# Moving the spread of the routing weights, and the turn that feeds it, within the tensor engine's expert pipeline

A Trainium2 kernel in raw Bass, reviewed for correctness before it was run.

## The reference

~~~python
import numpy as np
import jax
import jax.numpy as jnp
def _softmax(x, axis=-1):
    return jax.nn.softmax(x, axis=axis)
def _gelu(x):
    return jax.nn.gelu(x, approximate=True)
def _silu(x):
    return jax.nn.silu(x)
def _sigmoid(x):
    return jax.nn.sigmoid(x)
def _layernorm(x, axis=-1, eps=1e-05):
    m = jnp.mean(x, axis=axis, keepdims=True)
    v = jnp.var(x, axis=axis, keepdims=True)
    return (x - m) / jnp.sqrt(v + eps)
def _scatter_add(tgt, idx, src, axis=0):
    return tgt.at[idx].add(src)
def _segment_sum(src, seg, n):
    return jax.ops.segment_sum(src, seg, n)
kernel_name = 'mk_xattn_ffn_d1_seqx_r8_72af74'
def setup_inputs(seed: int=0):
    np.random.seed(seed)
    _w = jnp.asarray
    def _rec_inputs():
        import jax
        import jax.numpy as jnp
        _rk = jax.random.key(seed)
        x = -9.806e-05 + 1 * jax.random.normal(jax.random.fold_in(_rk, 1), (4, 512, 128), jnp.float32)
        _lenS = 512 - jax.random.randint(jax.random.fold_in(_rk, 7), (4,), 0, max(1, 512 // 4) + 1, jnp.int32)
        _lenS2 = 77 - jax.random.randint(jax.random.fold_in(_rk, 8), (4,), 0, max(1, 77 // 4) + 1, jnp.int32)
        _ctx_1024P = jax.random.normal(jax.random.fold_in(_rk, 11), (4, 16, 128), jnp.float32)
        _ctx_1024c = jax.random.dirichlet(jax.random.fold_in(_rk, 511), 0.3 * jnp.ones((16,), jnp.float32), (4, 77))
        _ctx_1024t = jnp.einsum('bsk,bkd->bsd', _ctx_1024c, _ctx_1024P)
        _ctx_1024t = _ctx_1024t * jax.lax.rsqrt(jnp.mean(jnp.square(_ctx_1024t)) + 1e-12) * 0.953939
        ctx_1024 = -1.52775e-05 + 0.999936 * (_ctx_1024t + 0.3 * jax.random.normal(jax.random.fold_in(_rk, 611), (4, 77, 128), jnp.float32))
        return (x, ctx_1024)
    x, ctx_1024 = _rec_inputs()
    def _L0_xattn_setup():
        import jax, jax.numpy as jnp
        import numpy as np
        D = 128
        NUM_ITERS = 3
        EPS = 1e-06
        SCALE = D ** (-0.5)
        def rmsnorm(x, w, eps=EPS):
            return x * jax.lax.rsqrt(jnp.mean(x * x, axis=-1, keepdims=True) + eps) * w
        def gru_cell(x, h, wih, whh, bih, bhh):
            gx = x @ wih.T + bih
            gh = h @ whh.T + bhh
            xr, xz, xn = jnp.split(gx, 3, axis=-1)
            hr, hz, hn = jnp.split(gh, 3, axis=-1)
            r = jax.nn.sigmoid(xr + hr)
            z = jax.nn.sigmoid(xz + hz)
            n = jnp.tanh(xn + r * hn)
            return (1.0 - z) * n + z * h
        key = jax.random.key(seed)
        ks = jax.random.split(key, 8)
        B, K, M, d = (8, 64, 512, D)
        w_std = d ** (-0.5)
        return {'slots': jax.random.normal(ks[0], (B, K, d), jnp.float32), 'P': jax.random.normal(ks[1], (B, M, d), jnp.float32), 'Wq': jax.random.normal(ks[2], (d, d), jnp.float32) * w_std, 'Wk': jax.random.normal(ks[3], (d, d), jnp.float32) * w_std, 'Wv': jax.random.normal(ks[4], (d, d), jnp.float32) * w_std, 'gru_wih': jax.random.normal(ks[5], (3 * d, d), jnp.float32) * w_std, 'gru_whh': jax.random.normal(ks[6], (3 * d, d), jnp.float32) * w_std, 'gru_bih': jnp.zeros((3 * d,), jnp.float32), 'gru_bhh': jnp.zeros((3 * d,), jnp.float32), 'slot_norm_w': jnp.ones((d,), jnp.float32), 'input_norm_w': jnp.ones((d,), jnp.float32)}
    _L0_xattn_all = _L0_xattn_setup()
    _L0_xattn_in = {k: v for k, v in _L0_xattn_all.items() if k in ('Wq', 'Wk', 'Wv', 'gru_wih', 'gru_whh', 'gru_bih', 'gru_bhh', 'slot_norm_w', 'input_norm_w')}
    del _L0_xattn_all
    def _L0_ffn_setup():
        import jax, jax.numpy as jnp
        import numpy as np
        TOP_K = 2
        def _gelu(x):
            return jax.nn.gelu(x, approximate=False)
        key = jax.random.key(seed)
        ks = jax.random.split(key, 6)
        B, S, D, F, E = (2, 256, 128, 256, 8)
        sc_g = 1.0 / np.sqrt(D)
        def xav(k, shape, fan_in, fan_out):
            lim = np.sqrt(6.0 / (fan_in + fan_out))
            return jax.random.uniform(k, shape, jnp.float32, -lim, lim)
        return {'x': jax.random.normal(ks[0], (B, S, D), jnp.float32), 'Wg': xav(ks[1], (D, E), D, E), 'Wu': xav(ks[2], (E, D, F), D, F), 'Wd': xav(ks[3], (E, F, D), F, D), 'W1': xav(ks[4], (D, F), D, F), 'W2': xav(ks[5], (F, D), F, D)}
    _L0_ffn_all = _L0_ffn_setup()
    _L0_ffn_in = {k: v for k, v in _L0_ffn_all.items() if k in ('Wg', 'Wu', 'Wd', 'W1', 'W2')}
    del _L0_ffn_all
    return {'x': x, 'ctx_1024': ctx_1024, 'L0_xattn_Wq': _L0_xattn_in['Wq'], 'L0_xattn_Wk': _L0_xattn_in['Wk'], 'L0_xattn_Wv': _L0_xattn_in['Wv'], 'L0_xattn_gru_wih': _L0_xattn_in['gru_wih'], 'L0_xattn_gru_whh': _L0_xattn_in['gru_whh'], 'L0_xattn_gru_bih': _L0_xattn_in['gru_bih'], 'L0_xattn_gru_bhh': _L0_xattn_in['gru_bhh'], 'L0_xattn_slot_norm_w': _L0_xattn_in['slot_norm_w'], 'L0_xattn_input_norm_w': _L0_xattn_in['input_norm_w'], 'L0_ffn_Wg': _L0_ffn_in['Wg'], 'L0_ffn_Wu': _L0_ffn_in['Wu'], 'L0_ffn_Wd': _L0_ffn_in['Wd'], 'L0_ffn_W1': _L0_ffn_in['W1'], 'L0_ffn_W2': _L0_ffn_in['W2']}
def reference(x, ctx_1024, L0_xattn_Wq, L0_xattn_Wk, L0_xattn_Wv, L0_xattn_gru_wih, L0_xattn_gru_whh, L0_xattn_gru_bih, L0_xattn_gru_bhh, L0_xattn_slot_norm_w, L0_xattn_input_norm_w, L0_ffn_Wg, L0_ffn_Wu, L0_ffn_Wd, L0_ffn_W1, L0_ffn_W2):
    import jax
    import jax.numpy as jnp
    def _L0_xattn_ref(slots, P, Wq, Wk, Wv, gru_wih, gru_whh, gru_bih, gru_bhh, slot_norm_w, input_norm_w):
        import jax, jax.numpy as jnp
        import numpy as np
        D = 128
        NUM_ITERS = 3
        EPS = 1e-06
        SCALE = D ** (-0.5)
        def rmsnorm(x, w, eps=EPS):
            return x * jax.lax.rsqrt(jnp.mean(x * x, axis=-1, keepdims=True) + eps) * w
        def gru_cell(x, h, wih, whh, bih, bhh):
            gx = x @ wih.T + bih
            gh = h @ whh.T + bhh
            xr, xz, xn = jnp.split(gx, 3, axis=-1)
            hr, hz, hn = jnp.split(gh, 3, axis=-1)
            r = jax.nn.sigmoid(xr + hr)
            z = jax.nn.sigmoid(xz + hz)
            n = jnp.tanh(xn + r * hn)
            return (1.0 - z) * n + z * h
        Pn = rmsnorm(P, input_norm_w)
        k_proj = Pn @ Wk.T
        v_proj = Pn @ Wv.T
        for _ in range(NUM_ITERS):
            sn = rmsnorm(slots, slot_norm_w)
            q_proj = sn @ Wq.T
            scores = jnp.einsum('bkd,bmd->bkm', q_proj, k_proj) * SCALE
            attn = jax.nn.softmax(scores, axis=-2)
            attn = attn / (jnp.sum(attn, axis=-1, keepdims=True) + EPS)
            updates = jnp.einsum('bkm,bmd->bkd', attn, v_proj)
            slots = gru_cell(updates, slots, gru_wih, gru_whh, gru_bih, gru_bhh)
        return slots
    def _L0_ffn_ref(x, Wg, Wu, Wd, W1, W2):
        import jax, jax.numpy as jnp
        import numpy as np
        TOP_K = 2
        def _gelu(x):
            return jax.nn.gelu(x, approximate=False)
        B, S, D = x.shape
        E = Wu.shape[0]
        T = B * S
        xt = x.reshape(T, D)
        probs = jax.nn.softmax(xt @ Wg, axis=-1)
        topv, topi = jax.lax.top_k(probs, TOP_K)
        topv = topv / jnp.sum(topv, axis=-1, keepdims=True)
        cw = jnp.zeros((T, E), x.dtype).at[jnp.arange(T)[:, None], topi].set(topv)
        h = _gelu(jnp.einsum('td,edf->tef', xt, Wu))
        y = jnp.einsum('tef,efd->ted', h, Wd)
        moe = jnp.einsum('ted,te->td', y, cw)
        shared = _gelu(xt @ W1) @ W2
        return (shared + moe).reshape(B, S, D)
    x = x + _L0_xattn_ref(_layernorm(x, axis=-1), ctx_1024, L0_xattn_Wq, L0_xattn_Wk, L0_xattn_Wv, L0_xattn_gru_wih, L0_xattn_gru_whh, L0_xattn_gru_bih, L0_xattn_gru_bhh, L0_xattn_slot_norm_w, L0_xattn_input_norm_w)
    x = x + _L0_ffn_ref(_layernorm(x, axis=-1), L0_ffn_Wg, L0_ffn_Wu, L0_ffn_Wd, L0_ffn_W1, L0_ffn_W2)
    return x
_drawn_inputs = setup_inputs
def setup_inputs(seed=0):
    import zlib
    import numpy as np
    out = dict(_drawn_inputs(seed))
    spreads = {'L0_xattn_gru_bih': (0.0, 0.1),
     'L0_xattn_gru_bhh': (0.0, 0.1),
     'L0_xattn_slot_norm_w': (1.0, 0.2),
     'L0_xattn_input_norm_w': (1.0, 0.2)}
    factors = {}
    for name, (base, spread) in spreads.items():
        noise = np.random.default_rng([zlib.crc32(name.encode()), seed]).standard_normal(out[name].shape)
        drawn = base * np.exp(spread * noise) if base else spread * noise
        out[name] = jnp.asarray(drawn.astype(out[name].dtype))
    for name, factor in factors.items():
        out[name] = (out[name] * factor).astype(out[name].dtype)
    return out
~~~

## The kernel before

This version passed the check below.

Parts that the change does not touch are left out, as marked.

~~~python
import concourse.bass as bass
from concourse import mybir
from contextlib import ExitStack
def slot_attention_moe_kernel(nc: bass.Bass, x, ctx_in, Wq, Wk, Wv, Wih, Whh, bih, bhh,
                              slot_w, input_w, Wg, Wu, Wd, W1, W2, out):
    fp32 = mybir.dt.float32
    f32r = mybir.dt.float32r
    ALU = mybir.AluOpType
    ACT = mybir.ActivationFunctionType
    AX = mybir.AxisListType
    B, S, D = x.shape
    M = ctx_in.shape[1]
    E, _, F = Wu.shape
    P = 128
    NT = S // P
    ROUNDS = 3
    STEPS = ROUNDS * B
    LAST = STEPS - B
    SCALE = float(D) ** -0.5
    RMS_EPS, SUM_EPS, LN_EPS = 1e-6, 1e-6, 1e-5
    FH = F // P
    NF = (E + 1) * FH
    NX = E * FH
    GATES = 3 * D
    NQ = 2 * NT
    WCOLS = 2 * NF * P
    WPART = WCOLS // LAST
    ROUTE = 9
    LAG = 4
    UPR, GR, HLR = 3, 3, 6
    VLOW = [0, 1, 4, 8, 12, 16]
    GLOW = [f for f in range(NF) if f not in VLOW]
    ctx = ExitStack()
    with ctx:
        def sb(name, shape, dt=fp32):
            return ctx.enter_context(nc.sbuf_tensor(name, shape, dt))
        def sem(name):
            return ctx.enter_context(nc.semaphore(name))
# ... lines 39 to 130 left out
        bank = [ctx.enter_context(nc.psum_tensor(f"bank{i}", [P, S], fp32)) for i in range(8)]
        SMALL, SCORE, RMSB, SUMB, RB, ZB, HNB, XNB = bank
        VALS = [bank[4], bank[5], bank[7], bank[4]]
        T, MID, Y = bank[1], bank[2], bank[7]
        UP = [bank[0], bank[3], bank[4]]
        CB = [bank[5], bank[6]]
# ... lines 137 to 174 left out
        def _(sp):
# ... lines 176 to 181 left out
            for b in range(1, B):
                sp.dma_start(x_tok[:, b * NT:(b + 1) * NT, :], x_v[:, b * NT:(b + 1) * NT, :]).then_inc(in_x[b], 16)
            sp.dma_start(w_up[:, 0:FH, :], W1.rearrange("d (h f) -> d h f", f=P)).then_inc(in_ffn, 16)
            sp.dma_start(w_ffn[:, FH * P:NF * P].rearrange("d (e f) -> d e f", e=E),
                         Wu.rearrange("e d f -> d e f")).then_inc(in_ffn, 16)
            sp.dma_start(w_down[:, 0:FH, :], W2.rearrange("(h f) d -> f h d", f=P)).then_inc(in_ffn, 16)
            sp.dma_start(w_down[:, FH:NF, :], Wd.rearrange("e (h f) d -> f (e h) d", f=P)).then_inc(in_ffn, 16)
            sp.dma_start(wg_sb[:], Wg).then_inc(in_wg, 16)
            for c in range(B):
# ... lines 191 to 194 left out
        def _(pool):
# ... lines 196 to 213 left out
            def body(k, b, lo):
                on = lambda first, last: lo is None or first <= lo <= last
                if on(-2, STEPS - 3):
                    pool.wait_ge(rms_arg, k + 3)
# ... lines 218 to 250 left out
            def chunk(c, static):
                for f in GLOW:
                    if f == 6 and static == 0:
                        difference(STEPS - 1)
                    if f == 5 and static != B - 1:
                        ln_pow(B + c + 1, 0)
                    pool.wait_ge(g_hi_ready, NF * c + f + 1)
# ... lines 258 to 264 left out
        def _(act):
# ... lines 266 to 294 left out
            def body(k, b, lo, fill=lambda: None):
                on = lambda first, last: lo is None or first <= lo <= last
                if on(0, STEPS - 1):
                    act.wait_ge(attn_ready, k + 1)
# ... lines 299 to 370 left out
            def hidden_high(c, f, wrapped):
                if f >= FH:
                    act.wait_ge(scaled, NX * c + f - FH + 1)
                if f >= HLR or wrapped:
                    act.wait_ge(down_done, NF * c + f - HLR + 1)
                if f == 0 and not wrapped:
                    act.wait_ge(xn_done, STEPS)
                src = gc if f >= FH else g
                nc.scalar.activation(g_hi[:, f % HLR, :], src[:, f % GR, :], ACT.Copy).then_inc(g_hi_ready, 1)
            def copy_y(c):
                act.wait_ge(down_done, NF * (c + 1))
                nc.scalar.activation(y_t, Y[:], ACT.Copy).then_inc(y_copied, 1)
            def chunk(c, static):
                for f in range(NF):
                    if f == 3 and static == 0:
                        gap(0)
                        candidate(STEPS - 1, (STEPS - 1) % 2)
                    if f == LAG and static != 0:
                        copy_y(c - 1)
                    if f == 9 and static != B - 1:
                        expert_input(c + 1)
                    if f == 15 and static != B - 1:
                        gap(c + 1)
                    if GR <= f < GR + FH:
                        act.wait_ge(v_lo_ready, len(VLOW) * c + f - GR + 1)
                    act.wait_ge(up_done, NF * c + f + 1)
# ... lines 397 to 408 left out
        def _(dve):
# ... lines 410 to 434 left out
            def normalise(n, slot, b, turned):
                dve.wait_ge(ln_rstd, n + 1)
                if turned is not None:
                    dve.wait_ge(ln_turned, turned)
                for j in range(NT):
# ... lines 440 to 477 left out
            def new_slots(s, b):
                dve.wait_ge(zd_ready, s + 1)
                nc.vector.scalar_tensor_tensor(h_t[:, b, :], zd[:], 0.5, nn[:, b % 2, :],
                                               ALU.mult, ALU.add).then_inc(h_ready, 1)
            def weights_low(s, p, first):
                dve.wait_ge(attn_hi_ready, s + 1)
                if first:
                    dve.wait_ge(pads_zeroed, 3)
                nc.vector.tensor_tensor(attn_lo[0:M, p, :], attn[:], attn_hi[0:M, p, :].bitcast(fp32),
# ... lines 487 to 494 left out
            def body(k, b, lo, fills=()):
                on = lambda first, last: lo is None or first <= lo <= last
                fill = lambda i: fills[i]() if i < len(fills) and fills[i] else None
                if on(0, STEPS - 1):
                    dve.wait_ge(sum_spread, k + 1)
# ... lines 500 to 627 left out
            def sum_of_two(b):
# ... lines 629 to 636 left out
                nc.vector.scalar_tensor_tensor(arg[:], pair[:].unsqueeze(2).broadcast_to([P, NT, E]), -0.5, lg[:],
                                               ALU.mult, ALU.add).then_inc(gap_arg, 1)
            def weigh_experts(b, first):
                dve.wait_ge(gap_ready, b + 1)
                nc.vector.scalar_tensor_tensor(cw[:], tgap[:], 1.0, half_top[:], ALU.add, ALU.mult).then_inc(cw_chain, 1)
                dve.wait_ge(cw_chain, 2 * b + 1)
                if not first:
                    dve.wait_ge(cw_turned, b)
                nc.vector.tensor_copy(cw_hl[:, :, 0, :], cw[:]).then_inc(cw_chain, 1)
# ... lines 646 to 674 left out
            def low_half(c, f):
                dve.wait_ge(g_hi_ready, NF * c + f + 1)
                src = gc if f >= FH else g
                nc.vector.tensor_tensor(g_lo[:, f % HLR, :], src[:, f % GR, :], g_hi[:, f % HLR, :].bitcast(fp32),
                                        ALU.subtract).then_inc(v_lo_ready, 1)
            def between(c, f, static):
                if static != 0 and f == 8:
                    store(c - 1)
                if static == 0:
# ... lines 684 to 697 left out
                n = B + c + 1
                if static != 0 and (f == 0 or f == 1):
                    if f == 0:
                        dve.wait_ge(x1_ready, B)
# ... lines 702 to 719 left out
            def chunk(c, static):
                for f in range(NF):
                    if f >= FH:
                        e = (f - FH) // FH
                        if f == 2 and static != B - 1:
                            dve.wait_ge(ln_stats, NT * (B + c + 2))
                        if f % FH == 0:
                            dve.wait_ge(cw_spread, E * c + e + 1)
                        if f < FH + GR:
                            if static != 0:
                                prior = NF - GR + f % GR
                                if prior in VLOW:
                                    dve.wait_ge(v_lo_ready, len(VLOW) * (c - 1) + VLOW.index(prior) + 1)
                                else:
                                    dve.wait_ge(g_lo_ready, len(GLOW) * (c - 1) + GLOW.index(prior) + 1)
                        elif f - GR in VLOW:
                            dve.wait_ge(v_lo_ready, len(VLOW) * c + VLOW.index(f - GR) + 1)
                        else:
                            dve.wait_ge(g_lo_ready, len(GLOW) * c + GLOW.index(f - GR) + 1)
                        dve.wait_ge(gelu_done, NF * c + f + 1)
                        nc.vector.tensor_tensor(gc[:, f % GR, :], g[:, f % GR, :], CB[e % 2][:],
                                                ALU.mult).then_inc(scaled, 1)
                    if f - 1 in VLOW:
                        low_half(c, f - 1)
                    between(c, f, static)
            chunk(0, 0)
            with dve.Fori(1, B - 1) as c:
                chunk(c, None)
            chunk(B - 1, B - 1)
            store(B - 1)
        @block.tensor
        def _(pe):
            def split_mm(dst, w_h, w_l, a_h, a_l, start=True, stop=True):
                nc.tensor.matmul(dst, w_h, a_l, start=start, stop=False)
                nc.tensor.matmul(dst, w_l, a_h, start=False, stop=False)
                return nc.tensor.matmul(dst, w_h, a_h, start=False, stop=stop)
            def idle(dst, n):
                for _ in range(n):
                    nc.tensor.matmul(dst[:], w_hi[:, 0:P], w_hi[:, 0:S], start=True, stop=True)
            pe.wait_ge(idle_ready, 1)
            idle(bank[7], 8)
            pe.wait_ge(ident_ready, 1)
            pe.wait_ge(in_ctx, 16)
            for b in range(B):
                last = nc.tensor.transpose(bank[3][:, b * M:(b + 1) * M], ctx_tok[:, b, :], ident[0:M, 0:M])
            last.then_inc(ctx_turned, 1)
            pe.wait_ge(in_wkq, 32)
            nc.tensor.matmul(bank[1][:, 0:D], wk_nat[:], wq_nat[:], start=True, stop=True).then_inc(keyw_done, 1)
            idle(bank[7], 4)
            def turn_gru(n):
                pe.wait_ge(in_gru[n], 16)
                for a in range(3):
                    last = nc.tensor.transpose(bank[4 + n][:, a * P:(a + 1) * P], gru_nat[:, 3 * n + a, :], ident[:])
                last.then_inc(gru_turned, 1)
            def turn_norm(n, slot, dst):
                pe.wait_ge(ln_scaled, n + 1)
                for j in range(NT):
                    last = nc.tensor.transpose(dst[:, j * P:(j + 1) * P], xn_tok[:, slot, j, :], ident[:])
                last.then_inc(ln_turned, 1)
            def project_values(b):
                nc.tensor.matmul(VALS[b][0:M, 0:GATES], ctx_t[:, b * M:(b + 1) * M], val_w[:],
                                 start=True, stop=True).then_inc(vals_done, 1)
            turn_gru(0)
            pe.wait_ge(in_rows, 64)
            nc.tensor.transpose(bank[2][:, 0:8], rows[:], ident[0:8, 0:8]).then_inc(cols_done, 1)
            idle(bank[7], 3)
            turn_norm(0, 0, bank[6])
            pe.wait_ge(ctx_copied, 1)
            pe.wait_ge(keyw_ready, 1)
            nc.tensor.matmul(bank[0][:, 0:B * M], key_w[:], ctx_t[:], start=True, stop=True).then_inc(keys_done, 1)
            idle(bank[7], 4)
            def body(k, b, lo, fills=()):
                on = lambda first, last: lo is None or first <= lo <= last
                fill = lambda i: fills[i]() if i < len(fills) and fills[i] else None
                def hidden(dst, n, b, stop):
                    own = slice(b * S, (b + 1) * S)
                    cols_of = slice(n * D, (n + 1) * D)
                    return split_mm(dst[:], whh_hi[:, cols_of], whh_lo[:, cols_of], in_hi[:, own], in_lo[:, own],
                                    stop=stop)
                def scores(s):
                    n = (b + 2) % B
                    pe.wait_ge(lo_ready, s + 1)
                    split_mm(SCORE[0:M, :], keys_hi[:, n * M:(n + 1) * M], keys_lo[:, n * M:(n + 1) * M],
                             in_hi[:, n * S:(n + 1) * S], in_lo[:, n * S:(n + 1) * S]).then_inc(scores_done, 1)
                def context(dst, n, start):
                    cols_of = slice(n * D, (n + 1) * D)
                    return split_mm(dst[:], vals_hi[:, b, cols_of], vals_lo[:, b, cols_of], attn_hi[:, b % 2, :],
                                    attn_lo[:, b % 2, :], start=start)
                if on(0, STEPS - 1):
                    if on(1, STEPS - 1):
                        pe.wait_ge(z_act, k)
                    hidden(ZB, 1, b, False)
                if lo == -2:
                    pe.wait_ge(keys_copied, 1)
                if on(-2, STEPS - 3):
                    pe.wait_ge(sq_ready, k + 3)
                    for j in range(NT):
                        last = nc.tensor.matmul(SMALL[:, j:j + 1], sq[:, b % 2, j * P:(j + 1) * P], ones[:],
                                                start=True, stop=True)
                    last.then_inc(sq_summed, 1)
                if on(0, STEPS - 1):
                    if on(1, STEPS - 1):
                        pe.wait_ge(hn_act, k)
                    hidden(HNB, 2, b, True).then_inc(hn_done, 1)
                    if lo == 0:
                        pe.wait_ge(vals_ready, B)
                    hidden(RB, 0, b, False)
                fill(0)
                if on(-1, STEPS - 2):
                    p = (b + 1) % 2
                    pe.wait_ge(rsum_ready, k + 2)
                    for j in range(NT):
                        last = nc.tensor.matmul(SMALL[:, NT + j:NT + j + 1], expo[:, p, j * P:(j + 1) * P],
                                                rsum[:, p:p + 1], start=True, stop=True)
                    last.then_inc(attn_summed, 1)
                fill(1)
                if on(0, STEPS - 1):
                    pe.wait_ge(attn_split, k + 1)
                    context(RB, 0, False).then_inc(r_done, 1)
                    context(ZB, 1, False).then_inc(z_done, 1)
                if on(-2, STEPS - 2):
                    pe.wait_ge(fac_split, k + 3)
                    nc.tensor.transpose(SMALL[0:2 * NQ, P:2 * P], fac_hl[:].bitcast(fp32), ident[:]).then_inc(fac_turned, 1)
                fill(2)
                if on(0, STEPS - 3):
                    scores(k + 2)
                if on(-2, STEPS - 2):
                    pe.wait_ge(row_ready, k + 3)
                if on(-2, STEPS - 3):
                    for j in range(NT):
                        last = nc.tensor.matmul(RMSB[:, j * P:(j + 1) * P], sel[:, j, :], fac_row[:],
                                                start=True, stop=True)
                    last.then_inc(rms_spread, 1)
                if lo == -2:
                    pe.wait_ge(keys_ready, 1)
                    scores(0)
                if on(-1, STEPS - 2):
                    for j in range(NT):
                        last = nc.tensor.matmul(SUMB[:, j * P:(j + 1) * P], sel[:, NT + j, :], fac_row[:],
                                                start=True, stop=True)
                    last.then_inc(sum_spread, 1)
                if lo == -1:
                    scores(1)
                if on(0, STEPS - 1):
                    if on(1, STEPS - 1):
                        pe.wait_ge(pre_ready, k)
                    if lo == 0:
                        pe.wait_ge(ln_copied, B)
                    context(XNB, 2, True).then_inc(xn_done, 1)
            pe.wait_ge(ones_ready, 1)
            pe.wait_ge(sel_ready, 1)
            def first_values():
                pe.wait_ge(valw_ready, 1)
                pe.wait_ge(whh_ready, 1)
                for b in range(3):
                    project_values(b)
            def fourth_values():
                pe.wait_ge(vals_ready, 1)
                project_values(3)
            def fourth_slots():
                pe.wait_ge(vals_ready, 3)
                turn_norm(3, 1, bank[7])
            body(-2, (-2) % B, -2, (None, lambda: idle(bank[7], 4), lambda: turn_norm(1, 1, bank[7])))
            turn_gru(1)
            pe.wait_ge(in_wv, 16)
            pe.wait_ge(wih_ready, 1)
            nc.tensor.matmul(bank[3][:, 0:GATES], wv_nat[:], wih_t[:], start=True, stop=True).then_inc(valw_done, 1)
            idle(bank[4], 4)
            body(-1, (-1) % B, -1, (first_values, lambda: turn_norm(2, 0, bank[6]), fourth_values))
            pe.wait_ge(vals_ready, 2)
            pe.wait_ge(ln_copied, 3)
            body(0, 0, 0, (None, fourth_slots))
            with pe.Fori(1, LAST - B + 2, B) as i:
                for j in range(B):
                    body(i + j, (1 + j) % B, None)
            def turn_h(b, dst=T):
                pe.wait_ge(h_ready, STEPS - B + b + 1)
                if b == 0:
                    pe.wait_ge(rms_copied, STEPS)
                elif b == 1:
                    pe.wait_ge(score_ready, STEPS)
                elif b == 2:
                    pe.wait_ge(route, 1)
                else:
                    pe.wait_ge(route, ROUTE + 1)
                for j in range(NT):
                    last = nc.tensor.transpose(dst[:, j * P:(j + 1) * P], h_t[:, b, j * P:(j + 1) * P], ident[:])
                last.then_inc(h_turned, 1)
            def logits(b):
                pe.wait_ge(xn_hi_ready, b + 1)
                for j in range(NT):
                    last = nc.tensor.matmul(T[:, j * E:(j + 1) * E], xn_t[:, j * P:(j + 1) * P], wg_sb[:],
                                            start=True, stop=True)
                last.then_inc(logits_done, 1)
            def turn_weights(b):
                pe.wait_ge(cw_split, b + 1)
                for j in range(NT):
                    last = nc.tensor.transpose(MID[0:2 * E, j * P:(j + 1) * P],
                                               cw_hl[:, j, :, :].rearrange("p a e -> p (a e)").bitcast(fp32), ident[:])
                last.then_inc(cw_turned, 1)
            def up(c, f, first):
                own = bass.ds(c * S, S)
                n = slice(f * P, (f + 1) * P)
                if f == 0:
                    pe.wait_ge(xn_lo_ready, c + 1)
                if f >= FH and f % FH == 1:
                    e = f // FH - 1
                    if e == 0:
                        if not first:
                            pe.wait_ge(cwrow_ready, c + 1)
                            pe.wait_ge(scaled, NX * c)
                    else:
                        if e >= 2 or not first:
                            pe.wait_ge(scaled, NX * c + FH * (e - 1))
                if f >= UPR or not first:
                    pe.wait_ge(gelu_done, NF * c + f - UPR + 1)
                split_mm(UP[f % UPR][:], w_hi[:, n], w_lo[:, n], in_hi[:, own], in_lo[:, own]).then_inc(up_done, 1)
                if f >= FH and f % FH == 1 and not (first and f == FH + 1):
                    spread_weights(c, f // FH - 1)
            def spread_weights(c, e):
                nc.tensor.matmul(CB[e % 2][:], sel[:, e, :], cw_row[:, bass.ds(c * S, S)],
                                 start=True, stop=True).then_inc(cw_spread, 1)
            def down(c, f, static):
                if f in VLOW:
                    pe.wait_ge(v_lo_ready, len(VLOW) * c + VLOW.index(f) + 1)
                else:
                    pe.wait_ge(g_lo_ready, len(GLOW) * c + GLOW.index(f) + 1)
                if f == 0 and static != 0:
                    pe.wait_ge(y_copied, c)
                n = slice((NF + f) * P, (NF + f + 1) * P)
                split_mm(Y[:], w_hi[:, n], w_lo[:, n], g_hi[:, f % HLR, :], g_lo[:, f % HLR, :],
                         start=f == 0, stop=f == NF - 1).then_inc(down_done, 1)
            def turn_y(c):
                pe.wait_ge(y_copied, c + 1)
                for j in range(NT):
                    last = nc.tensor.transpose(T[:, j * P:(j + 1) * P], y_t[:, j * P:(j + 1) * P], ident[:])
                last.then_inc(y_turned, 1)
            def chunk(c, static):
                ahead_too = static != B - 1
                for f in range(NF):
                    if f + LAG < NF:
                        up(c, f + LAG, static == 0)
                    elif ahead_too:
                        up(c + 1, f + LAG - NF, False)
                    if f == 0 and static == 0:
                        pe.wait_ge(cwrow_ready, 1)
                        pe.wait_ge(z_act, STEPS)
                        pe.wait_ge(hn_act, STEPS)
                        spread_weights(0, 0)
                        pe.wait_ge(pre_ready, STEPS)
                    down(c, f, static)
                    if f == 1 and static != 0:
                        turn_y(c - 1)
                    if f == 4 and static == 0:
                        turn_h(2)
                    if f == 5 and ahead_too:
                        turn_norm(B + c + 1, 0, MID)
                    if f == 9 and ahead_too:
                        if static == 0:
                            pe.wait_ge(x1_ready, 3)
                        else:
                            pe.wait_ge(y_added, c)
                        logits(c + 1)
                    if f == 12 and static == 0:
                        turn_h(3)
                    if f == 13 and ahead_too:
                        turn_weights(c + 1)
            for k in range(LAST + 1, STEPS - 2):
                body(k, k % B, k)
            turn_h(0, MID)
            body(STEPS - 2, (STEPS - 2) % B, STEPS - 2)
            def first_norm():
                turn_h(1)
                pe.wait_ge(x1_ready, 1)
                turn_norm(B, 0, MID)
            def first_logits():
                pe.wait_ge(in_wg, 16)
                pe.wait_ge(x1_ready, 2)
                logits(0)
            body(STEPS - 1, (STEPS - 1) % B, STEPS - 1, (None, first_norm, first_logits))
            pe.wait_ge(w_lo_ready, LAST)
            up(0, 0, True)
            up(0, 1, True)
            pe.wait_ge(r_act, STEPS)
            up(0, 2, True)
            up(0, 3, True)
            turn_weights(0)
            chunk(0, 0)
            with pe.Fori(1, B - 1) as c:
                chunk(c, None)
            chunk(B - 1, B - 1)
            turn_y(B - 1)
_INS = ['x', 'ctx_1024', 'L0_xattn_Wq', 'L0_xattn_Wk', 'L0_xattn_Wv', 'L0_xattn_gru_wih', 'L0_xattn_gru_whh',
        'L0_xattn_gru_bih', 'L0_xattn_gru_bhh', 'L0_xattn_slot_norm_w', 'L0_xattn_input_norm_w',
        'L0_ffn_Wg', 'L0_ffn_Wu', 'L0_ffn_Wd', 'L0_ffn_W1', 'L0_ffn_W2']
_OUTS = [((4, 512, 128), 'float32')]
def kernel(**inputs):
    import numpy as _np
    import concourse.bacc as _bacc
    from concourse import mybir as _mybir
    from concourse.bass_utils import run_bass_kernel_spmd as _run
    nc = _bacc.Bacc("TRN2", target_bir_lowering=False, num_devices=1)
    arrays, args = {}, []
    for name in _INS:
        a = _np.ascontiguousarray(inputs[name])
        arrays[f"in_{name}_dram"] = a
        args.append(nc.dram_tensor(f"in_{name}_dram", a.shape, _mybir.dt.from_np(a.dtype), kind="ExternalInput").ap())
    for i, (shape, dtype) in enumerate(_OUTS):
        dt = _mybir.dt.from_np(_np.dtype(dtype))
        args.append(nc.dram_tensor(f"out_{i}_dram", shape, dt, kind="ExternalOutput").ap())
    slot_attention_moe_kernel(nc, *args)
    r = _run(nc, [arrays], core_ids=[0])
    return r.results[0]["out_0_dram"]
~~~

## The change

Each expert's routing weights are broadcast over 128 partitions by a `sel` matmul into one of the two `CB` banks, and the vector engine multiplies the GELU output by that bank. The change issues this broadcast with the first of an expert's two up-projections instead of the second, so the weights are in PSUM one slot earlier and the scaling does not wait for them. The turn of the next chunk's weights moves one slot later, from `f == 13` to `f == 14`, to give the gate arithmetic more time.

~~~diff
--- before.py
+++ after.py
@@ -921,9 +921,9 @@
                 own = bass.ds(c * S, S)
                 n = slice(f * P, (f + 1) * P)
                 if f == 0:
                     pe.wait_ge(xn_lo_ready, c + 1)
-                if f >= FH and f % FH == 1:
+                if f >= FH and f % FH == 0:
                     e = f // FH - 1
                     if e == 0:
                         if not first:
                             pe.wait_ge(cwrow_ready, c + 1)
@@ -933,9 +933,9 @@
                             pe.wait_ge(scaled, NX * c + FH * (e - 1))
                 if f >= UPR or not first:
                     pe.wait_ge(gelu_done, NF * c + f - UPR + 1)
                 split_mm(UP[f % UPR][:], w_hi[:, n], w_lo[:, n], in_hi[:, own], in_lo[:, own]).then_inc(up_done, 1)
-                if f >= FH and f % FH == 1 and not (first and f == FH + 1):
+                if f >= FH and f % FH == 0 and not (first and f == FH):
                     spread_weights(c, f // FH - 1)
             def spread_weights(c, e):
                 nc.tensor.matmul(CB[e % 2][:], sel[:, e, :], cw_row[:, bass.ds(c * S, S)],
                                  start=True, stop=True).then_inc(cw_spread, 1)
@@ -981,9 +981,9 @@
                             pe.wait_ge(y_added, c)
                         logits(c + 1)
                     if f == 12 and static == 0:
                         turn_h(3)
-                    if f == 13 and ahead_too:
+                    if f == 14 and ahead_too:
                         turn_weights(c + 1)
             for k in range(LAST + 1, STEPS - 2):
                 body(k, k % B, k)
             turn_h(0, MID)
~~~

## The check

The check is the build for the chip, then a run in the instruction-level simulator with its race detector on. The run must end, and the outputs must be finite and agree with the reference within bounds. The ways it can end:

A. it passes
B. a data race: two accesses to the same memory (SBUF, PSUM or DRAM) that nothing orders, a PSUM bank conflict among them
C. a semaphore race: a wait that different increments can meet, or an increment or clear that is not ordered with a wait and can change what the wait sees
D. deadlock or hang: instructions wait on each other for ever, whether the build finds the cycle, the simulator stops, or the run times out
E. NaN or inf turns up in an output or on the way
F. wrong values: finite, but they differ from the reference by more than the check allows
G. a read of memory that was never written or still holds another tile's data, or an access out of bounds
H. the build refuses the kernel: no space, an operand or instruction that the hardware rules do not allow, or a check of the builder such as low-precision accumulation
I. the chip stops the program with an error

## The review, before the run

Numbers used: FH = 2, NF = 18, NX = 16, E = 8, LAG = 4, UPR = 3. The spread for expert e moves from `up(c, 2e+3)` to `up(c, 2e+2)`.

**Steady state, `first` False.** Expert 0 of chunk c+1 is spread by `up(c+1, 2)`, which the PE issues at slot 16 of chunk c. It still waits for `cwrow_ready >= c+2` and `scaled >= NX*(c+1)`. `turn_weights(c+1)` at slot 14 comes earlier in PE order, so its producer is ahead.

The wait for `scaled` needs f = 17 scaled. That needs `up(c, 17)` (slot 13) and the low half of f = 14. `hidden_high(c, 14)` wants `down_done >= NF*c + 9`, and 16 downs have been issued. No cycle appears here.

For e >= 2, the wait `NX*c + FH*(e-1)` still covers the last reader of `CB[e % 2]`. It asks for f = 2e-1 scaled, and the UPR wait in the same call already asks for that GELU. Expert 1 reuses bank 6 after `scaled >= NX*c`, already waited for by expert 0.

**Tightened waits in chunk 0.** The wait for `scaled` now stands before `turn_h(2)` (slot 4) and before `turn_h(3)` (slot 12). If the vector engine waits for those turns before it scales f = 5 or f = 13, the engines would block each other. The hidden part of `between` decides that. It is a lesser doubt, because it lies after the next point.

**Start of chunk 0, the place that deserves the least trust.** The prologue issues `up(0, 0..3, True)` and `turn_weights(0)`. The new exclusion `not (first and f == FH)` correctly suppresses expert 0 in `up(0, 2, True)`.

Then `chunk(0, 0)` at f = 0 calls `up(0, 4, True)`. Now `4 % FH == 0`, so e = 1. The guard `if e >= 2 or not first` is false, so neither `cwrow_ready` nor `scaled` is waited for. The only wait is `gelu_done >= 2`. After the matmuls, `spread_weights(0, 1)` runs at once.

Only after that call returns does the code reach `pe.wait_ge(cwrow_ready, 1)`, `pe.wait_ge(z_act, STEPS)`, `pe.wait_ge(hn_act, STEPS)` and `spread_weights(0, 0)`. Before the change, slot 0 spread nothing from `up(0, 4)`; expert 1 came with `up(0, 5)` at slot 1, behind all those waits.

Two conflicts follow:

- **`cw_row`.** `spread_weights(0, 1)` reads `cw_row[:, 0:512]` on the PE. The evacuation of `MID` into `cw_row`, on another engine, starts only after `cw_turned` from the `turn_weights(0)` just before. Nothing orders that write before this read: `gelu_done >= 2` precedes `gap(0)` on the scalar engine, hence precedes the weights. If the read wins, it takes memory not yet written.
- **`CB[0]`, bank 5.** `cw_spread` now rises first for expert 1, then for expert 0. The vector engine's `dve.wait_ge(cw_spread, E * c + e + 1)` at f = 2 wants 1, which expert 1's matmul in bank 6 supplies. Its multiply then reads bank 5 while `spread_weights(0, 0)` may not have run or may be writing. This is an unordered PE write against a vector read on one bank, which the Trainium skill's PSUM page treats as a collision.

The early write of bank 6 also passes the explicit `hn_act` wait. Scalar-engine program order may cover that one through `gelu_done`.

**Checked and found safe.** The total of `cw_spread` is still 8 per chunk, and all its increments come from the PE in order. `up_done`, `down_done` and `cw_turned` counts are unchanged. Shapes, dtypes and the arithmetic are untouched. `MID` at slot 14 still follows `turn_norm(..., MID)` at slot 5 and the wait for `cw_split`.

The two unordered accesses occur at the first slot of the first expert chunk, whatever the data. The remaining doubt is whether unwritten `cw_row` shows first as NaN.

A 2%, B 76%, C 2%, D 6%, E 6%, F 2%, G 5%, H 0.5%, I 0.5%.

Forecast: B

## The result

The version failed with a data race.

~~~text
RaceCondition: Single-core race (core 0)
WRITE(cw_row) without proper synchronization with prior op READ(cw_row) which is PE instruction #554, but this WRITE is only synchronized with PE instructions through #550.
Prior Instruction I-2465 :  PE Matmult out=[dt.float32@bank6_set:[[512, 128], [1, 512]]] in=[dt.float32r@cw_row_set:[[2048, 16], [1, 512]], dt.float32r@sel_set+128:[[1024, 16], [1, 128]]] start_tensor_calc=True stop_tensor_calc=True tile_size=(32, 128) tile_position=(0, 0)  update:S[cw_spread]++1
Current Instruction I-1432 : DVE TensorScalarPtr wait:S[cw_turned]>=1 out=[dt.float32r@cw_row_set:[[2048, 16], [1, 512]]] in=[dt.float32@bank2_set:[[512, 16], [1, 512]], 1] op0=AluOpType.mult reverse0=False op1=AluOpType.bypass reverse1=False apply_transpose=False is_tensor_scalar_addr=False is_scalar_tensor_tensor=False is_tensor_tensor_scan=False negate_second_output=False  update:S[cwrow_ready]++1
~~~

## The repair

A later version passed the same check. Against the failing version:

~~~diff
--- before.py
+++ after.py
@@ -928,19 +928,19 @@
                         if not first:
                             pe.wait_ge(cwrow_ready, c + 1)
                             pe.wait_ge(scaled, NX * c)
                     else:
                         if e >= 2 or not first:
                             pe.wait_ge(scaled, NX * c + FH * (e - 1))
                 if f >= UPR or not first:
                     pe.wait_ge(gelu_done, NF * c + f - UPR + 1)
                 split_mm(UP[f % UPR][:], w_hi[:, n], w_lo[:, n], in_hi[:, own], in_lo[:, own]).then_inc(up_done, 1)
-                if f >= FH and f % FH == 0 and not (first and f == FH):
+                if f >= FH and f % FH == 0 and not (first and f <= 2 * FH):
                     spread_weights(c, f // FH - 1)
             def spread_weights(c, e):
                 nc.tensor.matmul(CB[e % 2][:], sel[:, e, :], cw_row[:, bass.ds(c * S, S)],
                                  start=True, stop=True).then_inc(cw_spread, 1)
             def down(c, f, static):
                 if f in VLOW:
                     pe.wait_ge(v_lo_ready, len(VLOW) * c + VLOW.index(f) + 1)
                 else:
                     pe.wait_ge(g_lo_ready, len(GLOW) * c + GLOW.index(f) + 1)
@@ -960,18 +960,19 @@
                     if f + LAG < NF:
                         up(c, f + LAG, static == 0)
                     elif ahead_too:
                         up(c + 1, f + LAG - NF, False)
                     if f == 0 and static == 0:
                         pe.wait_ge(cwrow_ready, 1)
                         pe.wait_ge(z_act, STEPS)
                         pe.wait_ge(hn_act, STEPS)
                         spread_weights(0, 0)
+                        spread_weights(0, 1)
                         pe.wait_ge(pre_ready, STEPS)
                     down(c, f, static)
                     if f == 1 and static != 0:
                         turn_y(c - 1)
                     if f == 4 and static == 0:
                         turn_h(2)
                     if f == 5 and ahead_too:
                         turn_norm(B + c + 1, 0, MID)
                     if f == 9 and ahead_too:
~~~

## Which parts matter

Each of these was run through the same check:

- only the part of the repair at lines 937 to 937 (from `if f >= FH and f % FH == 0 and not (first and f == FH):`) of the failing version: deadlocked ("DeadlockException: Deadlock detected! / simulate(): machine quiescent with 6 timeline(s) still parked — deadlock: /   core 0 I-1543: parked on SemWait { wait: SyncWait { sync_type: semaphore, id: 207, ant_name: Some("cw_spread"), wait_mode: sem_ge_imm, wait_value: Some(8), wait_reg: None }, receive_overhead_ns: 11 }")
- only the part of the repair at lines 969 to 969 (from `pe.wait_ge(pre_ready, STEPS)`) of the failing version: failed with a data race, as before

## Why

The tool names one pair. The reader is a PE matmul with `sel_set+128` as an input and `bank6` as its output. `sel[:, e, :]` has 128 columns per expert and `CB = [bank[5], bank[6]]`, so this is `spread_weights(c, 1)`. The writer is the vector instruction that waits for `cw_turned` >= 1, moves 16 rows of bank 2 (`MID`) into `cw_row` and increments `cwrow_ready`. Both belong to chunk 0.

The cause is the new test `f % FH == 0 and not (first and f == FH)`. With FH = 2, expert 1's spread moves from `up(0, 5)` to `up(0, 4)`. With LAG = 4, `up(0, 4, True)` is the first statement of `chunk(0, 0)` at f = 0. It stands in front of `pe.wait_ge(cwrow_ready, 1)`. Before the change, expert 1 came with slot 1, behind that wait.

The waits inside `up(0, 4, True)` do not help. Here e = 1, and `if e >= 2 or not first:` is false. The only wait is `gelu_done` >= 4 - 3 + 1 = 2. The scalar engine reaches GELU 1 before `gap(0)`, and the weights that `turn_weights(0)` transposes come after `gap(0)`. So that wait holds nothing back by then.

The PE order is the transposes of `turn_weights(0)`, then three matmuls of `split_mm`, then the spread. The message fits: the writer is ordered after PE #550, and the reader is #554, four later. So `cw_turned` orders the write after the last transpose but not against the spread. The tool lists the read as the prior access, so expert 1 was spread before its row was stored.

Two parts of the repair work together:

- **`f <= 2 * FH` in the exclusion** removes the early read at f = 4. Alone it deadlocked. Chunk 0 then has seven spreads (expert 0 and experts 2 to 7).
 - The waiter is `dve.wait_ge(cw_spread, E * c + e + 1)` at f = 16, e = 7, which wants 8. The parked value is 8.
 - By the code, the only source of an eighth increment is `up(1, 2, False)`, at slot 16 of chunk 0 on the PE. Before that it waits for `cwrow_ready` >= 2 and for `scaled` >= 16.
 - The vector engine has scaled f = 2 to 15, which is 14, when it parks.
- **`spread_weights(0, 1)` after `spread_weights(0, 0)`** restores the missing increment and weights, behind `cwrow_ready`, `z_act` and `hn_act`. Alone it raced as before, because the early spread was still there.

Together they are a cure. Expert 1's read now follows the write, and `cw_spread` rises in the order expert 0, expert 1, and so on, which is what the vector engine's counts assume.

The moved waits on `scaled` and the move of `turn_weights(c + 1)` to `f == 14` are kept in the passing version, so they did not cause the failure.

The run stopped at `cw_row`. It does not show whether the other consequence would have been reported: the first `cw_spread` came from expert 1, so the vector engine could read bank 5 before expert 0's spread.

## On a chip

Yes, by the code: the only wait the PE has between the transposes and the spread, `gelu_done >= 2`, is already met, while the vector write must first see `cw_turned`, so expert 1 of chunk 0 could be weighted with whatever `cw_row` held before. The vector engine could also read bank 5 while the PE writes it, which the Trainium skill's page "PSUM — Partial Sum Buffer" describes as a collision error with wrong data. No run on a chip is shown.

## The review in hindsight

The review was right, in both the letter and the place. The deciding step was to substitute numbers into the first call of `chunk(0, 0)`: `4 % FH == 0`, e = 1, the guard false, and the spread issued before `pe.wait_ge(cwrow_ready, 1)`. It also checked that the remaining wait, `gelu_done >= 2`, gave no order against the store into `cw_row`. The tool named that very pair.

It said that `cw_spread` now rises for expert 1 before expert 0, while the count per chunk stays 8. The deadlock of the half repair bears out that this count matters.

One doubt stayed open that the later run closes: the tightened waits on `scaled` in chunk 0. The repaired version keeps them and passes.

## What to carry to other kernels

When an issue point in a software pipeline moves earlier by one step, recompute which loop slot each special-cased prologue item falls in, and look at what waits stand in front of it there. Here moving by one f carried expert 1 across the only wait on its input, while the exclusion still covered only expert 0. When such an item is taken out of the loop, put it back explicitly, behind the waits for its input and for the memory it writes: dropping it leaves a counting semaphore one short, and the run above deadlocked on that. If one semaphore counts several producers, check that they still come in the order that the consumer's counts assume.
